# A change to a kernel

A Trainium2 kernel in raw Bass. Each change is traced through the code before it is run; then its result is given, and at the end why.

## The inputs

From the reference program:

~~~python
kernel_name = 'mk_seq_postln_d2_jaxref_r8_9d0209'
~~~

The reference program's inputs, by name, type and shape:

~~~text
L0_attn_input: float32 [8, 512, 128]
L0_attn_qkv: float32 [128, 3, 16, 64]
L0_attn_q_bias: float32 [16, 64]
L0_attn_positional: float32 [32, 16, 64]
L0_attn_out_kernel: float32 [1024, 128]
L0_attn_out_bias: float32 [128]
L0_ffn_Wg: float32 [128, 8]
L0_ffn_bg: float32 [8]
L0_ffn_W1: float32 [8, 128, 256]
L0_ffn_b1: float32 [8, 256]
L0_ffn_W2: float32 [8, 256, 128]
L0_ffn_b2: float32 [8, 128]
L1_attn_wq: float32 [128, 128]
L1_attn_bq: float32 [128]
L1_attn_wk: float32 [128, 128]
L1_attn_bk: float32 [128]
L1_attn_wv: float32 [128, 128]
L1_attn_bv: float32 [128]
L1_attn_wo: float32 [128, 128]
L1_attn_bo: float32 [128]
L1_attn_wfq: float32 [128, 128]
L1_attn_bfq: float32 [128]
L1_attn_wfg: float32 [128, 128]
L1_attn_bfg: float32 [128]
L1_attn_up: float32 [16, 1, 8]
L1_attn_uz: float32 [16, 1, 8]
L1_ffn_gate_w: float32 [128, 8]
L1_ffn_w1: float32 [8, 128, 512]
L1_ffn_w2: float32 [8, 512, 128]
~~~

## The kernel

This version passes the check below. Parts that the changes do not touch are left out, as marked.

~~~python
from contextlib import ExitStack
import numpy as np
import concourse.bass as bass
from concourse import mybir
F32 = mybir.dt.float32
F16 = mybir.dt.float16
BF16 = mybir.dt.bfloat16
U32 = mybir.dt.uint32
ALU = mybir.AluOpType
ACT = mybir.ActivationFunctionType
AX = mybir.AxisListType
ds = bass.ds
P = 128
B, S, D = 8, 512, 128
# ... lines 15 to 78 left out
def layer_norm_apply(nc, dve, m, n, y, mv, rstd, out):
    dve.wait_ge(m.rstd_ready, n + 1)
    for c in range(QC):
        last = nc.vector.tensor_scalar(out[:, c, :], y[:, c, :], mv[:, c, 0:1], rstd[:, c:c + 1],
                                       ALU.subtract, ALU.mult)
# ... lines 84 to 91 left out
def setup_phase(nc, io, m):
    with ExitStack() as ctx:
        sb = lambda name, shape, dt: ctx.enter_context(nc.sbuf_tensor(name, shape, dt))
        sem = lambda name: ctx.enter_context(nc.semaphore(name))
# ... lines 96 to 169 left out
        def _(dve):
# ... lines 171 to 175 left out
            for b in range(B):
                dve.wait_ge(xt_hi, b + 1)
                nc.vector.tensor_tensor(m.xt_l[:, b * S:(b + 1) * S], tp[b % 2][:, :], m.xt_h[:, b * S:(b + 1) * S],
                                        ALU.subtract).then_inc(xt_lo, 1)
# ... lines 180 to 193 left out
            for lo, hi, src in parts:
                steps.done(nc.vector.tensor_tensor(m.w_l[:, :, lo:hi], src, m.w_h[:, :, lo:hi], ALU.subtract))
# ... lines 196 to 201 left out
            nc.vector.tensor_tensor(m.wo_l[:, :, :], wo_raw[:, :, :], m.wo_h[:, :, :], ALU.subtract)
            for h in range(2):
                nc.vector.tensor_tensor(m.k_l[h][:, :], tab32[:, :], m.k_h[h][:, :], ALU.subtract)
# ... lines 205 to 212 left out
            nc.vector.tensor_tensor(m.w_l[:, :, 64:192], wps[:, :, :].rearrange("p a (b n) -> p (a b) n", n=P),
                                    m.w_h[:, :, 64:192], ALU.subtract)
        @block.gpsimd
        def _(pool):
# ... lines 217 to 226 left out
            for hi, lo, src in kv:
                nc.gpsimd.tensor_tensor(lo, src, hi, ALU.subtract)
def rel_attention_phase(nc, io, m):
    with ExitStack() as ctx:
        sb = lambda name, shape, dt: ctx.enter_context(nc.sbuf_tensor(name, shape, dt))
        sem = lambda name: ctx.enter_context(nc.semaphore(name))
# ... lines 233 to 488 left out
        def _(dve):
# ... lines 490 to 519 left out
            def o_low(n):
                dve.wait_ge(o_hi, n + 1)
                nc.vector.tensor_tensor(o_l[:, :], pv_ps[:, :], o_h[:, :], ALU.subtract).then_inc(o_lo, 1)
# ... lines 523 to 574 left out
        def _(pool):
            def split(rows, src, hi, lo, chain_n):
# ... lines 577 to 580 left out
                return nc.gpsimd.tensor_tensor(lo, src, hi, ALU.subtract)
# ... lines 582 to 607 left out
def moe_top2_phase(nc, io, m):
    with ExitStack() as ctx:
        sb = lambda name, shape, dt: ctx.enter_context(nc.sbuf_tensor(name, shape, dt))
        sem = lambda name: ctx.enter_context(nc.semaphore(name))
        FC = F0 // P
        w1_h, w1_l = (sb(n, [P, E0 * F0], F16) for n in ("w1_h", "w1_l"))
        w2_h, w2_l = (sb(n, [P, E0 * FC * D], F16) for n in ("w2_h", "w2_l"))
        wg_h, wg_l = (sb(n, [P, E0], F16) for n in ("wg_h", "wg_l"))
        b1_cols = sb("b1_cols", [P, E0 * FC], F32)
# ... lines 617 to 624 left out
        hid32 = [[sb(f"hid32_{k}{c}", [P, S], F32) for c in range(FC)] for k in range(2)]
        hid_h = [[sb(f"hid_h{k}{c}", [P, S], F16) for c in range(FC)] for k in range(2)]
        hid_l = [[sb(f"hid_l{k}{c}", [P, S], F16) for c in range(FC)] for k in range(2)]
# ... lines 628 to 639 left out
        h_mm, h_relu, h_hi, h_lo = ([sem(f"f_{n}{c}") for c in range(FC)] for n in ("h_mm", "h_relu", "h_hi", "h_lo"))
        y_out = [sem(f"f_y_out{k}") for k in range(2)]
        y_mm, aw_split = sem("f_y_mm"), sem("f_aw_split")
        def schedule(eng, unit, stats, norm):
            def tile(t, behind):
# ... lines 645 to 653 left out
                half = E0 // 2 * t + E0 // 2 - 1
                unit(E0 * t + E0 - 2, half, 0, t, E0 - 1, t, E0 - 2)
                unit(E0 * t + E0 - 1, half, 1, t + 1, 0, t, E0 - 1)
# ... lines 657 to 673 left out
        def _(pe):
            for t in range(B):
# ... lines 676 to 680 left out
                if t == 0:
                    pe.wait_ge(m.f0_loaded, m.F0_LOADS)
                    nc.tensor.transpose(hid_ps[0][:, 0:E0 * FC], m.b1_rows[:, :], m.ident[0:E0 * FC, 0:E0 * FC]).then_inc(b1_mm, 1)
# ... lines 684 to 704 left out
            def hidden(n, k, t, e):
                for c in range(FC):
# ... lines 707 to 712 left out
            def unit(n, half, k, tn, en, t, e):
                hidden(n + 1, 1 - k, tn, en)
                pe.wait_ge(y_out[k], half + 1)
                w_hi, w_lo = ([w[:, ds((e * FC + f) * D, D)] for f in range(FC)] for w in (w2_h, w2_l))
                for f in range(FC):
                    pe.wait_ge(h_hi[f], n + 1)
                    for c in range(QC):
                        cs = slice(c * P, (c + 1) * P)
                        nc.tensor.matmul(y_ps[k][:, cs], hid_h[k][f][:, cs], w_hi[f], start=(f == 0 and c == 0), stop=False,
                                         skip_group_check=True)
                        nc.tensor.matmul(y_ps[k][:, cs], hid_h[k][f][:, cs], w_lo[f], start=False, stop=False,
                                         skip_group_check=True)
                for f in range(FC):
                    pe.wait_ge(h_lo[f], n + 1)
                    for c in range(QC):
                        cs = slice(c * P, (c + 1) * P)
                        mm = nc.tensor.matmul(y_ps[k][:, cs], hid_l[k][f][:, cs], w_hi[f], start=False,
                                              stop=(f == FC - 1), skip_group_check=True)
                mm.then_inc(y_mm, 1)
            pe.wait_ge(w_split, 4)
            pe.wait_ge(b1_out, 1)
            hidden(0, 0, 0, 0)
            biases()
            schedule(pe, unit, lambda t: None, lambda t: None)
        @block.scalar
        def _(act):
            nc.scalar.preload_act_table(ACT.Exp)
            for t in range(B):
                act.wait_ge(xt_mm, t + 1)
                nc.scalar.activation(m.xt_h[:, t * S:(t + 1) * S], tok_ps[t % 4], ACT.Copy).then_inc(xt_hi, 1)
                if t == 0:
                    act.wait_ge(b1_mm, 1)
                    nc.scalar.activation(b1_cols[:, :], hid_ps[0][:, 0:E0 * FC], ACT.Copy).then_inc(b1_out, 1)
            act.wait_ge(shifted, 1)
            nc.scalar.activation(logit[:, :, :], logit[:, :, :], ACT.Exp).then_inc(exps_done, 1)
            def relu(n, k, e):
                for c in range(FC):
                    act.wait_ge(h_mm[c], n + 1)
                    nc.scalar.activation(hid32[k][c][:, :], hid_ps[2 * k + c][:, :], ACT.Relu,
                                         bias=b1_cols[:, ds(e * FC + c, 1)]).then_inc(h_relu[c], 1)
                    if c == 0:
                        nc.scalar.activation(hid_h[k][c][:, :], hid_ps[2 * k + c][:, :], ACT.Relu,
                                             bias=b1_cols[:, ds(e * FC + c, 1)]).then_inc(h_hi[c], 1)
            act.wait_ge(b1_out, 1)
            relu(0, 0, 0)
            for k in range(2):
                act.wait_ge(ct_mm, k + 1)
                nc.scalar.activation(comb_t_h[:, k * S:(k + 1) * S], xt_ps[k][0:QC * E0, :], ACT.Copy).then_inc(ct_out, 1)
            schedule(act, lambda n, half, k, tn, en, t, e: relu(n + 1, 1 - k, en), lambda t: None, lambda t: None)
        @block.vector
        def _(dve):
            steps = Steps(dve, dsteps)
            dve.wait_ge(m.f0_loaded, m.F0_LOADS)
            nc.vector.tensor_copy(wg_h[:, :], m.wg_raw[:, :]).then_inc(wg_split, 1)
            dve.wait_ge(wg_split, 1)
            nc.vector.tensor_tensor(wg_l[:, :], m.wg_raw[:, :], wg_h[:, :], ALU.subtract).then_inc(wg_split, 1)
            nc.vector.tensor_copy(b2_h[:, :], m.b2_blocks[:, :]).then_inc(wg_split, 1)
            dve.wait_ge(wg_split, 3)
            nc.vector.tensor_tensor(b2_l[:, :], m.b2_blocks[:, :], b2_h[:, :], ALU.subtract).then_inc(wg_split, 1)
            for t in range(B):
                dve.wait_ge(xt_hi, t + 1)
                nc.vector.tensor_tensor(m.xt_l[:, t * S:(t + 1) * S], tok_ps[t % 4], m.xt_h[:, t * S:(t + 1) * S],
                                        ALU.subtract).then_inc(xt_lo, 1)
            dve.wait_ge(lg_mm, B)
            lg_ps = y_ps[0][:, 0:NCH * E0].rearrange("p (c e) -> p c e", e=E0)
            steps.step(nc.vector.tensor_tensor(logit[:, :, :], lg_ps, m.bg_bc[:, :].unsqueeze(1).to_broadcast([P, NCH, E0]), ALU.add))
            steps.step(nc.vector.tensor_reduce(lmax[:, :], logit[:, :, :], AX.X, ALU.max))
            nc.vector.tensor_tensor(logit[:, :, :], logit[:, :, :], lmax[:, :].unsqueeze(2).to_broadcast([P, NCH, E0]),
                                    ALU.subtract).then_inc(shifted, 1)
            dve.wait_ge(exps_done, 1)
            wide = lambda a: a[:, :].unsqueeze(2).to_broadcast([P, NCH, E0])
            iota = m.iota8[:, :].unsqueeze(1).to_broadcast([P, NCH, E0])
            full = lambda a: a[:, :, :]
            steps.step(nc.vector.tensor_scalar(full(held), full(logit), 1.0, -float(E0), ALU.is_ge, ALU.mult))
            steps.step(nc.vector.tensor_tensor(full(held), full(held), iota, ALU.add))
            steps.step(nc.vector.tensor_reduce(best[:, :], full(held), AX.X, ALU.min))
            steps.step(nc.vector.tensor_tensor(full(pick[0]), full(held), wide(best), ALU.is_equal))
            steps.step(nc.vector.scalar_tensor_tensor(full(left), full(pick[0]), -2.0, full(logit), ALU.mult, ALU.add))
            steps.step(nc.vector.tensor_reduce(second[:, :], full(left), AX.X, ALU.max))
            steps.done(nc.vector.tensor_scalar(share[:, :], second[:, :], 1.0, None, ALU.add))
            steps.step(nc.vector.tensor_tensor(full(held), full(left), wide(second), ALU.is_ge))
            steps.done(nc.vector.reciprocal(share[:, :], share[:, :]))
            steps.step(nc.vector.scalar_tensor_tensor(full(held), full(held), -float(E0), iota, ALU.mult, ALU.add))
            steps.step(nc.vector.tensor_reduce(best[:, :], full(held), AX.X, ALU.min))
            steps.step(nc.vector.tensor_tensor(full(pick[1]), full(held), wide(best), ALU.is_equal))
            steps.step(nc.vector.tensor_tensor(full(pick[1]), full(pick[1]), wide(second), ALU.mult))
            steps.step(nc.vector.tensor_tensor(full(comb), full(pick[0]), full(pick[1]), ALU.add))
            nc.vector.tensor_tensor(full(comb), full(comb), wide(share), ALU.mult).then_inc(comb_done, 1)
            for k in range(2):
                ks = slice(k * S, (k + 1) * S)
                dve.wait_ge(ct_out, k + 1)
                nc.vector.tensor_tensor(comb_t_l[:, ks], xt_ps[k][0:QC * E0, :], comb_t_h[:, ks], ALU.subtract).then_inc(ct_lo, 1)
            for t in range(B):
                dve.wait_ge(b2_mm, t + 1)
                xs = m.x[:, t * QC:(t + 1) * QC, :].rearrange("p c d -> p (c d)")
                nc.vector.tensor_tensor(xs, y_ps[t % 2][:, :], xs, ALU.add).then_inc(b2_out, 1)
# ... lines 809 to 819 stand in the diff
                                                         m_flat(comb)[:, ds(t * (QC * E0) + c * E0 + e, 1)], xc, ALU.mult, ALU.add)
                ins.then_inc(y_out[k], 1)
            def stats(t):
                dve.wait_ge(y_out[1], E0 // 2 * (t + 1) + 1)
                vector_gate(nc, m)
                layer_norm_stats(nc, dve, m, B + t, tokens(t), st, mv)
            def norm(t):
                layer_norm_apply(nc, dve, m, B + t, tokens(t), mv, rstd, tokens(t))
            tokens = lambda t: m_flat(m.x)[:, ds(t * S, S)].rearrange("p (c d) -> p c d", d=D)
            nc.vector.memset(m.gate_v[:, :], 0.0).then_inc(y_out[0], 1)
            nc.vector.memset(m.gate_v2[:, :], 0.0).then_inc(y_out[1], 1)
            high(0, 0)
            schedule(dve, unit, stats, norm)
# ... lines 833 to 840 stand in the diff
                nc.gpsimd.affine_select(out=hi[:, :], in_=flat, compare_op=ALU.is_ge, fill=0.0, base=0,
                                        pattern=[[1, flat.shape[-1]]], channel_multiplier=0).then_inc(w_split, 1)
            pool.wait_ge(w_split, 2)
            for lo, hi, raw in ((w1_l, w1_h, m.w1_raw), (w2_l, w2_h, m.w2_raw)):
                nc.gpsimd.tensor_tensor(lo[:, :], m_flat(raw), hi[:, :], ALU.subtract).then_inc(w_split, 1)
            pool.wait_ge(m.a_loaded, m.A_LOADS)
            matrices = []
            for k in range(5):
                raw, hi, lo = (t[:, k, :] for t in (m.a_w, m.a_w_h, m.a_w_l))
                if k < 2:
                    raw = raw.rearrange("p (g h d) -> p g d h", g=4, h=4)
                    hi, lo = (t.rearrange("p (g d h) -> p g d h", g=4, h=4) for t in (hi, lo))
                matrices.append((raw, hi, lo))
            for raw, hi, lo in matrices:
                nc.gpsimd.tensor_copy(hi, raw).then_inc(aw_split, 1)
            pool.wait_ge(aw_split, 5)
            for raw, hi, lo in matrices:
                nc.gpsimd.tensor_tensor(lo, raw, hi, ALU.subtract)
            low(0, 0)
            schedule(pool, lambda n, half, k, tn, en, t, e: low(n + 1, 1 - k),
                     lambda t: layer_norm_gpsimd(nc, pool, m, B + t, mv, ve, rstd), lambda t: None)
def gauss_attention_phase(nc, io, m):
    with ExitStack() as ctx:
        sb = lambda name, shape, dt: ctx.enter_context(nc.sbuf_tensor(name, shape, dt))
        sem = lambda name: ctx.enter_context(nc.semaphore(name))
        G = 4
        SC = 64.0
        K_SCALE = SC * D1 ** -0.5
        w_h, w_l = m.a_w_h, m.a_w_l
        upz = sb("a_upz", [P, 2 * H1], F32)
        head_mask = sb("a_head_mask", [P, H1], F32)
        bk_s = sb("a_bk_s", [P, 1], F32)
        bf = sb("a_bf", [P, 1], F32)
        gbias = sb("a_gbias", [P, 1], F32)
        qsum = sb("a_qsum", [P, 1], F32)
        ident16 = sb("a_ident16", [P, P], F16)
        xs = sb("a_xs", [P, QC, D], F32)
        xt_h, xt_l = (sb(n, [P, S], F16) for n in ("a_xt_h", "a_xt_l"))
        q32, k32, c32, v32 = (sb(n, [P, S], F32) for n in ("a_q32", "a_k32", "a_c32", "a_v32"))
        q_h, q_l, k_h, k_l, coef_t = (sb(n, [P, S], F16) for n in ("a_q_h", "a_q_l", "a_k_h", "a_k_l", "a_coef_t"))
        epz = sb("a_epz", [P, QC, 2 * H1], F32)
        cent = sb("a_cent", [P, QC, H1], F32)
        ca, cb, cc = (sb(n, [P, QC, H1], F32) for n in ("a_ca", "a_cb", "a_cc"))
        coef = sb("a_coef", [P, QC, G, 8, G], F16)
        qop = sb("a_qop", [P, G, S], F16)
        kop = sb("a_kop", [P, G, G, S], F16)
        vaug = sb("a_vaug", [P, QC, H1, 32], F32)
        nm = [sb(f"a_nm{k}", [P, QC, G], F16) for k in range(2)]
        nm_t = [sb(f"a_nm_t{k}", [G, S], F16) for k in range(2)]
        pt = [[sb(f"a_pt{k}{r}", [P, 2, S], F32) for r in range(2)] for k in range(2)]
        pvs = sb("a_pvs", [P, S], F32)
        rsum = sb("a_rsum", [P, QC, G], F32)
        ctxt = sb("a_ctx", [P, QC, P], F32)
        ct_h, ct_l = (sb(n, [P, S], F16) for n in ("a_ct_h", "a_ct_l"))
        xres = sb("a_xres", [P, QC, D], F32)
        y = sb("a_y", [P, QC, D], F32)
        st = sb("a_st", [P, QC, 6], F32)
        mv = sb("a_mv", [P, QC, 2], F32)
        ve = sb("a_ve", [P, QC], F32)
        rstd = sb("a_rstd", [P, QC], F32)
        s_ps = [ctx.enter_context(nc.psum_tensor(f"a_s{k}", [P, S], F32)) for k in range(2)]
        st_ps = [ctx.enter_context(nc.psum_tensor(f"a_st{r}", [P, 2, S], F32)) for r in range(2)]
        pv_ps = ctx.enter_context(nc.psum_tensor("a_pv", [P, S], F32))
        misc = ctx.enter_context(nc.psum_tensor("a_misc", [P, S], F32))
        misc16 = misc[:, :].bitcast(F16)
        names = lambda *a: [sem("a_" + n) for n in a]
        setup_done, kzero, kconst, vset = names("setup_done", "kzero", "kconst", "vset")
        misc_mm, misc_out = names("misc_mm", "misc_out")
        xs_in, xt_hi, ct_hi, q_split, k_split, pool_steps = names("xs_in", "xt_hi", "ct_hi", "q_split", "k_split", "pool_steps")
        cf_steps, coef_done, vaug_done, pvs_done, ctx_steps, xres_done = names(
            "cf_steps", "coef_done", "vaug_done", "pvs_done", "ctx_steps", "xres_done")
        ln_dve, pv_mm, parts_out, cent_done, cf_pool = names("ln_dve", "pv_mm", "parts_out", "cent_done", "cf_pool")
        s_mm, max_done, st_mm, exp_done = ([sem(f"a_{n}{k}") for k in range(2)] for n in ("s_mm", "max_done", "st_mm", "exp_done"))
        op_in = [sem(f"a_op_in{g}") for g in range(G)]
        nm_in = [sem(f"a_nm_in{g}") for g in range(G)]
        OP_LOADS = (1 + G) * 16
        PARTS = 7 * 16
        q_dram = nc.dram_tensor("q_parts", (4, 32, G, S), F16).ap()
        k_dram = nc.dram_tensor("k_parts", (3, 32, G, S), F16).ap()
        PREP = ["XT", "Q", "K", "GB", "F", "PZ", "CF", "V"]
# ... lines 921 to 940 left out
        def schedule(eng, do):
# ... lines 942 to 952 left out
            def batch(kind, b):
                behind, own = kind != "first", kind != "tail"
                for at in range(SLOTS if own else 12):
# ... lines 956 to 960 left out
                    for half, table in ((0, MIDDLE), (1, END)):
                        step("scores", half, head, unit)
                        if half and kind == "tail" and at == 6:
                            step("value", b - 1, G - 1, QC - 1)
                        if half and s == 2 and (at < 8 and behind or at >= 8 and own):
# ... lines 966 to 1035 left out
        def _(pe):
# ... lines 1037 to 1086 left out
            def scores(half, head, unit):
                for c in range(2 * half, 2 * half + 2):
# ... lines 1089 to 1102 left out
                if unit and half and not first:
# ... lines 1104 to 1197 left out
        def _(dve):
# ... lines 1199 to 1211 left out
            def low(name, hi, lo, signal):
                def run(kind, b, nb):
                    used(kind, b, name)
                    dve.wait_ge(signal, nb + 1)
                    nc.vector.tensor_tensor(lo[:, :], misc[:, :], hi[:, :], ALU.subtract).then_inc(misc_out, 1)
# ... lines 1217 to 1231 left out
            def maxima(half, head, unit):
# ... lines 1233 to 1236 left out
                if hh == 0 and half == 0:
                    dve.wait_ge(nm_in[(g + 2) % G], 16 * (b + 1) if g >= 2 else 16 * b)
                for c in range(2 * half, 2 * half + 2):
# ... lines 1240 to 1263 left out
        def _(pool):
# ... lines 1265 to 1268 left out
            def split(name, src, hi, lo, done, at):
                def run(kind, b, nb):
# ... lines 1271 to 1276 left out
                    nc.gpsimd.tensor_tensor(lo[:, :], src[:, :], hi[:, :], ALU.subtract).then_inc(done, 1)
# ... lines 1278 to 1300 left out
            def polynomial(kind, b, nb):
# ... lines 1302 to 1309 left out
                for hi, lo, t in ((0, 2, ca), (3, 4, cb), (5, 6, cc)):
                    last = nc.gpsimd.tensor_tensor(coef[:, :, :, lo, :], by_group(t[:, :, :]), coef[:, :, :, hi, :], ALU.subtract)
# ... lines 1312 to 1316 left out
def moe_capacity_phase(nc, io, out, m):
    with ExitStack() as ctx:
        sb = lambda name, shape, dt: ctx.enter_context(nc.sbuf_tensor(name, shape, dt))
        sem = lambda name: ctx.enter_context(nc.semaphore("c_" + name))
        FC = F1 // P
# ... lines 1322 to 1337 left out
        hid = [sb(f"c_hid{k}", [P, FC, CAP], F32) for k in range(2)]
# ... lines 1339 to 1357 left out
        slots_done, tri_in, zeros_set, zeroed, scattered, xe_in, h_mm, relu_done, y_mm, y_out, stored = (sem(n) for n in (
            "slots_done", "tri_in", "zeros_set", "zeroed", "scattered", "xe_in", "h_mm", "relu_done", "y_mm", "y_out", "stored"))
# ... lines 1360 to 1365 left out
        def _(sp):
# ... lines 1367 to 1372 left out
            for e in range(E1):
                sp.wait_ge(y_out, e + 1)
# ... lines 1375 to 1401 left out
        def _(pe):
# ... lines 1403 to 1424 left out
            def hidden(e):
# ... lines 1426 to 1428 left out
                for f in range(FC):
# ... lines 1430 to 1432 left out
            def output(e):
                pe.wait_ge(relu_done, e + 1)
                if e >= 2:
                    pe.wait_ge(y_out, e - 1)
                for j in range(2):
                    for f in range(FC):
                        mm = nc.tensor.matmul(y_ps[e % 2][0:HALF, j * D:(j + 1) * D],
                                              hid[e % 2][:, f, j * HALF:(j + 1) * HALF], m.e_w2[:, e, f, :],
                                              start=(f == 0), stop=(f == FC - 1))
# ... lines 1442 to 1477 left out
        def _(dve):
# ... lines 1479 to 1484 left out
            steps.step(nc.vector.tensor_tensor(wg_l[:, :], m.e_wg[:, :], wg_h[:, :], ALU.subtract))
            def low_parts(t):
                dve.wait_ge(xt_hi, t + 1)
                nc.vector.tensor_tensor(m.xt_l[:, t * S:(t + 1) * S], tok_ps[t % 4], m.xt_h[:, t * S:(t + 1) * S],
                                        ALU.subtract).then_inc(xt_lo, 1)
            def shift(h):
# ... lines 1491 to 1493 left out
                nc.vector.tensor_tensor(logit[:, chunks(h), :], lg, wide(lmax[:, chunks(h)], count[h]), ALU.subtract).then_inc(shifted, 1)
# ... lines 1495 to 1545 left out
            for e in range(E1):
                dve.wait_ge(y_mm, e + 1)
                nc.vector.tensor_copy(ye[:, 2 * e:2 * e + 2, :], y_ps[e % 2][0:HALF, 0:2 * D].rearrange("p (j d) -> p j d", d=D)).then_inc(y_out, 1)
# ... lines 1549 to 1603 left out
        m.x = sb("x_tok", [P, NCH, D], F32)
# ... lines 1605 to 1676 left out
~~~

## The check

Each version is built for the chip and then run in the instruction-level simulator with its race detector on. The run must end, and the outputs must be finite and agree with the reference within bounds. A version can fail by a data race, a semaphore race, a deadlock, NaN or inf, wrong values, a read of memory that it has not written, or a refusal by the build. The simulator fills memory that was never written with NaN and refuses most reads of bytes that still belong to an earlier tile.

## Change 1, to the kernel above

~~~diff
--- before.py
+++ after.py
@@ -809,11 +809,10 @@
             def high(n, k):
                 dve.wait_ge(h_relu[1], n + 1)
                 nc.vector.tensor_copy(hid_h[k][1][:, :], hid32[k][1][:, :]).then_inc(h_hi[1], 1)
-                dve.wait_ge(h_hi[1], n + 1)
-                nc.vector.tensor_tensor(hid_l[k][1][:, :], hid32[k][1][:, :], hid_h[k][1][:, :], ALU.subtract).then_inc(h_lo[1], 1)
             def unit(n, half, k, tn, en, t, e):
                 high(n + 1, 1 - k)
                 dve.wait_ge(y_mm, n + 1)
+                dve.wait_ge(y_out[1 - k], half + 1 + k)
                 for c in range(QC):
                     xc = m_flat(m.x)[:, ds(t * S + c * D, D)]
                     ins = nc.vector.scalar_tensor_tensor(xc, y_ps[k][:, c * D:(c + 1) * D],
@@ -833,8 +832,9 @@
         @block.gpsimd
         def _(pool):
             def low(n, k):
-                pool.wait_ge(h_hi[0], n + 1)
-                nc.gpsimd.tensor_tensor(hid_l[k][0][:, :], hid32[k][0][:, :], hid_h[k][0][:, :], ALU.subtract).then_inc(h_lo[0], 1)
+                for f in range(FC):
+                    pool.wait_ge(h_hi[f], n + 1)
+                    nc.gpsimd.tensor_tensor(hid_l[k][f][:, :], hid32[k][f][:, :], hid_h[k][f][:, :], ALU.subtract).then_inc(h_lo[f], 1)
             pool.wait_ge(m.f0_loaded, m.F0_LOADS)
             for hi, raw in ((w1_h, m.w1_raw), (w2_h, m.w2_raw)):
                 flat = m_flat(raw)
~~~

### Trace

1. Hunks in order.
 - DVE `high(n, k)` loses its wait on `h_hi[1]` and the subtract that wrote `hid_l[k][1]` and incremented `h_lo[1]`.
 - DVE `unit` gains `dve.wait_ge(y_out[1 - k], half + 1 + k)` ahead of the `xc` accumulation.
 - Pool `low(n, k)` becomes a loop over `f in range(FC)`, reading `hid32[k][f]` and `hid_h[k][f]`, writing `hid_l[k][f]` and incrementing `h_lo[f]`.

2. Counts of the new DVE wait. The two memsets give `y_out[0]`=1 and `y_out[1]`=1, and each unit adds one to its own k.
 - n=0, k=0, half=0 needs `y_out[1]`>=1, met by the memset.
 - n=1, k=1, half=0 needs `y_out[0]`>=2, met by memset plus unit 0.
 - n=2, k=0, half=1 needs `y_out[1]`>=2, met by unit 1.
 - The last pair of tile t has half=E0/2·t+E0/2-1. Its k=1 unit needs half+2, which is what its k=0 partner produces.
 Every required increment precedes the wait on DVE itself, so it cannot block. Only DVE increments these semaphores, one after another, so the target names exactly the previous unit.

3. Does losing the `h_hi[1]` wait expose `xc`? Each unit reads and writes the same `xc` as the previous expert of that tile. The Trainium skill's Vector engine page says the DRAIN does not make a same-engine read-after-write safe, so a semaphore is needed. Formerly the wait on the copy issued after the previous accumulation served. Now the previous unit's last instruction carries `ins.then_inc(y_out[k], 1)` and the next unit waits for it. The four columns c=0..3 are disjoint, and VectorE is strict FIFO, so the c=3 increment stands for the earlier three.

4. First trip: `xc` was last written by the `b2_out` adds, and `comb` by the `comb_done` multiply. Both stand ahead of the gate memsets in the DVE stream, and unit 0 waits `y_out[1]`>=1 from the second memset. The PE chain behind `y_mm` also follows. Both reads are covered.

5. Does Pool have its inputs for f=1? `hid32[k][1]` is written by ACT with `h_relu[1]`; DVE waits n+1 on it, copies, and increments `h_hi[1]`. Pool waits `h_hi[1]`>=n+1, which orders both the copy and, through DVE's wait, the relu. For n=0 the values are 1, 1; for n=1 they are 2, 2. Other DVE work cannot raise `h_hi[1]` early: only `high` increments it.

6. Write-after-read on `hid_l[k][1]`: `low(n+2, k)` overwrites what PE read in unit n. Pool needs `h_hi[1]`>=n+3, from `high(n+2, k)` inside DVE unit n+1, which follows DVE unit n's `y_mm`>=n+1. That increment sits on the final low matmul of unit n. With n=0: Pool's third write comes after `y_mm`=1. Ordered.

7. Can ACT overwrite `hid32[k][1]` while Pool still reads it? This reader has moved engine. `relu(n+2)` waits `h_mm[1]`>=n+3; PE issues `hidden(n+2)` in unit n+1, after unit n's `pe.wait_ge(h_lo[f], n + 1)` for both f. Pool's increment of `h_lo[1]` follows its read, so the chain Pool, PE, ACT holds. The body of `hidden` is left out, but its place in PE order is visible.

8. `hid_h[k][1]` is overwritten by `high(n+2, k)` on DVE. DVE has passed `y_mm`>=n+1, which PE gives only after `h_lo[1]`>=n+1. Pool's read of copy n is therefore finished, as are PE's reads.

9. Deadlock check. Pool's unit n now waits for DVE's `high(n+1)`, the first act of DVE unit n. DVE unit n then waits for `y_mm` n+1, needing Pool's `low(n+1-1)`, issued in Pool unit n-1 or as `low(0, 0)`. Pool's `stats` and DVE's `stats`/`norm` come from the same `schedule`, so the added dependency runs forward in that common order. The left-out lines of `schedule` are shared by all engines. Calls of `high` and `low` stay paired one to one.

10. Legality: the Pool operands are SBUF tensors, F32 and F16, as for f=0; no PSUM is touched. `hid_ps[2 * k + c]` indicates FC=2, and `h_hi`, `h_lo` have FC entries. Pool instructions for f=0 and f=1 share no bytes.

11. Scratch of the norm: `norm(t)` reads `mv`, which `stats(t+1)` rewrites. Between them unit accumulations increment `y_out` and later waits meet them, so FIFO completion covers `norm`.

12. Weighing: no fault found. The riskiest new access is Pool's read of `hid32[k][1]` against ACT's rewrite, closed by `pe.wait_ge(h_lo[f], n + 1)`; the `xc` chain is closed by the new `y_out[1 - k]` wait. The forecast is a pass.

Verdict before the run: it passes the check (chance of passing: 90 in 100).

### Result

The version passed the check. It also gave the right result on a Trainium2 chip.

## Why change 1 passed

A near version failed with a data race:

~~~text
RaceCondition: Single-core race (core 0)
READ(x_tok) without proper synchronization with prior op WRITE(x_tok) which is DVE instruction #1482, but this READ is only synchronized with DVE instructions through #1481.
Prior Instruction I-4013 : DVE TensorScalarPtr wait:S[f_y_mm]>=1 out=[dt.float32@x_tok_set:[[4096, 128], [1, 128]]] in=[dt.float32@fps4_set:[[512, 128], [1, 128]], dt.float32@comb_set:[[256, 128], [1, 1]], dt.float32@x_tok_set:[[4096, 128], [1, 128]]] op0=AluOpType.mult reverse0=False op1=AluOpType.add reverse1=False apply_transpose=False is_tensor_scalar_addr=False is_scalar_tensor_tensor=True is_tensor_tensor_scan=False negate_second_output=False 
[cut]
~~~

From that version to this one:

~~~diff
--- before.py
+++ after.py
@@ -813,4 +813,5 @@
                 high(n + 1, 1 - k)
                 dve.wait_ge(y_mm, n + 1)
+                dve.wait_ge(y_out[1 - k], half + 1 + k)
                 for c in range(QC):
                     xc = m_flat(m.x)[:, ds(t * S + c * D, D)]
~~~

Each DVE unit accumulates into `xc`, the same slice of `m.x` for successive experts of a tile. The change removes `dve.wait_ge(h_hi[1], n + 1)`, whose wait on a copy issued after the previous unit's accumulation had also covered that accumulation. What remains, `dve.wait_ge(y_mm, n + 1)`, is a PE signal and does not cover the preceding DVE unit.

The near version lacks only the new wait. Its message names a WRITE(x_tok) by DVE #1482, I-4013, which waits `f_y_mm` >= 1 and so belongs to unit 0. The later READ was synchronized only through #1481. The reader's line is cut; it is likely unit 1's read of the same `xc`.

With `dve.wait_ge(y_out[1 - k], half + 1 + k)`, unit 1 needs `y_out[0]` >= 2: one from the memset and one from `ins.then_inc(y_out[k], 1)` at the end of unit 0. VectorE's queue is strict FIFO, so the c=3 increment covers c=0 to 2. The Trainium skill's Vector engine page says that the DRAIN does not make a same-engine read-after-write safe and that a semaphore removes the stale read; the message shows that the race detector asks for such a wait here.

The subtract moved to Pool is ordered too: it waits `h_hi[f]`, and PE waits `h_lo[f]` before later units let `hid32`, `hid_h` or `hid_l` be rewritten.

The trace in hindsight. The forecast was right. Steps 2 and 3 decided it: the counts 1, 2, 2 for units 0, 1 and 2 recount correctly, and step 3 names both the lost cover and its replacement. Steps 5 to 8 close the Pool handover of `hid_l`, `hid32` and `hid_h`. Step 9 rests partly on the left-out lines of `schedule`, and step 7 on the left-out body of `hidden`. The result settles both doubts: no deadlock and no race was reported, and the chip run gave the right result.

To carry over. When a block is moved off an engine, check which same-engine accumulations its removed wait also ordered, and count that the replacement wait reaches the previous unit's last increment.
